# A change to a kernel

A Trainium2 kernel in Tile for eight cores. Each change is traced through the code before it is run; then its result is given, and at the end why.

## The inputs

From the reference program:

~~~python
kernel_name = 'mk_seq_preln_d1_jaxref_r2_aa6592'
_drawn_inputs = setup_float32
def setup_float32(seed: int=0):
    np.random.seed(seed)
    _w = jnp.asarray
    def _L0_attn_setup():
        import jax, jax.numpy as jnp
        import numpy as np
        BATCH, SEQ, D_MODEL = (4, 1024, 512)
        D_STATE, D_CONV = (16, 4)
        def _silu(u):
            return u * jax.nn.sigmoid(u)
        key = jax.random.key(0)
        ks = jax.random.split(key, 6)
        s = 0.02
        x = jax.random.normal(ks[0], (BATCH, SEQ, D_MODEL), jnp.float32)
        in_proj_w = jax.random.normal(ks[1], (2 * D_MODEL, D_MODEL), jnp.float32) * s
        conv_w = jax.random.normal(ks[2], (D_MODEL, D_CONV), jnp.float32) * s
        conv_b = jax.random.normal(ks[3], (D_MODEL,), jnp.float32) * s
        x_proj_w = jax.random.normal(ks[4], (2 * D_STATE + 1, D_MODEL), jnp.float32) * s
        A_log = jnp.log(jnp.broadcast_to(jnp.arange(1, D_STATE + 1, dtype=jnp.float32), (D_MODEL, D_STATE)))
        D_param = jnp.ones((D_MODEL,), jnp.float32)
        out_proj_w = jax.random.normal(ks[5], (D_MODEL, D_MODEL), jnp.float32) * s
        return {'x': x, 'in_proj_w': in_proj_w, 'conv_w': conv_w, 'conv_b': conv_b, 'x_proj_w': x_proj_w, 'A_log': A_log, 'D_param': D_param, 'out_proj_w': out_proj_w}
    _L0_attn_in = _L0_attn_setup()
    def _L0_ffn_setup():
        import jax, jax.numpy as jnp
        import numpy as np
        TOP_K = 2
        EPS = 1e-10
        key = jax.random.key(0)
        k1, k2, k3, k4 = jax.random.split(key, 4)
        B, S, H, E = (4, 1024, 512, 8)
        tokens = jax.random.normal(k1, (B, S, H), dtype=jnp.float32)
        router_w = jax.random.normal(k2, (E, H), dtype=jnp.float32) * (1.0 / np.sqrt(H))
        router_b = jax.random.normal(k3, (E,), dtype=jnp.float32) * 0.01
        expert_weights = jax.random.normal(k4, (E, H, H), dtype=jnp.float32) * (1.0 / np.sqrt(H))
        return {'tokens': tokens, 'router_w': router_w, 'router_b': router_b, 'expert_weights': expert_weights}
    _L0_ffn_in = _L0_ffn_setup()
    _d = {'L0_attn_x': _L0_attn_in['x'], 'L0_attn_in_proj_w': _L0_attn_in['in_proj_w'], 'L0_attn_conv_w': _L0_attn_in['conv_w'], 'L0_attn_conv_b': _L0_attn_in['conv_b'], 'L0_attn_x_proj_w': _L0_attn_in['x_proj_w'], 'L0_attn_A_log': _L0_attn_in['A_log'], 'L0_attn_D_param': _L0_attn_in['D_param'], 'L0_attn_out_proj_w': _L0_attn_in['out_proj_w'], 'L0_ffn_router_w': _L0_ffn_in['router_w'], 'L0_ffn_router_b': _L0_ffn_in['router_b'], 'L0_ffn_expert_weights': _L0_ffn_in['expert_weights']}
    _x0 = _d['L0_attn_x']
    _d['L0_attn_x'] = jax.random.normal(jax.random.fold_in(jax.random.key(0), 1), (8, 1024, 512), dtype=_x0.dtype)
    del _x0
    return _d
def setup_float32(seed=0):
    import zlib
    import numpy as np
    out = dict(_drawn_inputs(seed))
    spreads = {'L0_attn_D_param': (1.0, 0.6)}
    factors = {'L0_attn_in_proj_w': 2.886,
     'L0_attn_conv_w': 3.533,
     'L0_attn_conv_b': 3.38,
     'L0_attn_x_proj_w': 8.0,
     'L0_attn_A_log': 8.0,
     'L0_attn_out_proj_w': 2.727}
    for name, (base, spread) in spreads.items():
        noise = np.random.default_rng([zlib.crc32(name.encode()), seed]).standard_normal(out[name].shape)
        drawn = base * np.exp(spread * noise) if base else spread * noise
        out[name] = jnp.asarray(drawn.astype(out[name].dtype))
    for name, factor in factors.items():
        out[name] = (out[name] * factor).astype(out[name].dtype)
    return out
def setup_inputs():
    return {k: jnp.asarray(v).astype(jnp.bfloat16) for k, v in setup_float32(0).items()}
~~~

## The kernel

This version passes the check below.

~~~python
from contextlib import ExitStack
from concourse import mybir, bass
import concourse.tile as tile
from concourse.libnrt import PhysicalAddress, logical_to_physical_core_id, get_dma_mask_from_physical
BF = mybir.dt.bfloat16
F32 = mybir.dt.float32
U32 = mybir.dt.uint32
ALU = mybir.AluOpType
AF = mybir.ActivationFunctionType
ET = mybir.EngineType
L, D, NS, NE, DT = 1024, 512, 16, 8, 4
CHUNKS = [256, 384, 256, 128]
PIECES = [2, 3, 2, 1]
LA, LAG, NDBD, NH, STAG = 9, 8, 32, 6, 12
LM = max(CHUNKS)
LN_EPS = 1e-5
EPS = 1e-10
def input_shard_spec():
    return {"L0_attn_x": (("core_a", "core_b", "hbm"), None, None)}
def route(arm, r_src, r_dst):
    base = arm.logical - arm.logical % 8
    s = logical_to_physical_core_id(base + r_src, arm.node_id_4)
    d = logical_to_physical_core_id(base + r_dst, arm.node_id_4)
    pa = PhysicalAddress.from_phys(d, node_id=arm.node_id_4)
    return pa, get_dma_mask_from_physical(s, d)
class Streams:
    def __init__(self):
        self.items = []
    def add(self, gen, delay=1):
        self.items.append([gen, delay])
    def tick(self):
        for it in list(self.items):
            it[1] -= 1
            if it[1] <= 0:
                try:
                    it[1] = next(it[0]) or 1
                except StopIteration:
                    self.items.remove(it)
    def drain(self, n=2000):
        while self.items:
            self.tick()
            n -= 1
            assert n, "streams stuck"
class Banks:
    def __init__(self, pool):
        self.pool, self.tags, self.live = pool, ["mm"], 0
    def free(self):
        return self.live < 2 * len(self.tags)
    def take(self, shape, dtype=F32):
        self.live += 1
        tag = self.tags[0]
        self.tags = self.tags[1:] + [tag]
        return self.pool.tile(shape, dtype, name=tag, tag=tag, bufs=2)
    def drop(self):
        self.live -= 1
def kernel(tc, ins, outs):
    nc = tc.nc
    V, A, P, T, S = nc.vector, nc.scalar, nc.gpsimd, nc.tensor, nc.sync
    x_in = ins["L0_attn_x"]
    out = outs[0]
    NCH = len(CHUNKS)
    NL = L // 128
    starts = [sum(CHUNKS[:i]) for i in range(NCH)]
    with (
        tc.sbuf_pool(name="const", bufs=1) as cp,
        tc.sbuf_pool(name="work", bufs=1) as wp,
        tc.psum_pool(name="psum", bufs=1) as pp,
        tc.tile_pool(name="dram", bufs=1, space=bass.MemoryType.DRAM) as dp,
    ):
        def w_tile(shape, dtype, name, bufs):
            return wp.tile(shape, dtype, name=name, tag=name, bufs=bufs)
        resp = [cp.tile([128, n, D], BF, name=f"x{i}") for i, n in enumerate(PIECES)]
        xt = res = [resp[i][:, j] for i, n in enumerate(PIECES) for j in range(n)]
        win = cp.tile([128, DT, 2 * D], BF, name="win")
        cw = cp.tile([128, DT, 4], BF, name="cw")
        cb = cp.tile([128, DT], BF, name="cb")
        alog = cp.tile([128, DT, NS], BF, name="alog")
        dpar = cp.tile([128, DT], BF, name="dpar")
        wxr = cp.tile([33, D], BF, name="wxr")
        wo = cp.tile([128, DT, D], BF, name="wo")
        rwr = cp.tile([NE, D], BF, name="rwr")
        rb = cp.tile([1, NE], BF, name="rb")
        wexp = cp.tile([128, NE, DT, D], BF, name="wexp")
        ident = cp.tile([128, 128], BF, name="ident")
        identf = cp.tile([128, 128], F32, name="identf")
        ones = cp.tile([128, 128], BF, name="ones")
        epst = cp.tile([128, 1], F32, name="epst")
        iota = cp.tile([128, 2, NE], F32, name="iota")
        carry = cp.tile([128, DT, NS], BF, name="carry")
        cbf = cp.tile([128, DT], F32, name="cbf")
        nega = cp.tile([128, DT, NS], F32, name="nega")
        cdiag = cp.tile([128, DT, 4, 128], BF, name="cdiag")
        ddiag = cp.tile([128, DT, 128], BF, name="ddiag")
        wx = cp.tile([128, DT, 33], BF, name="wx")
        rw = cp.tile([128, DT, NE], BF, name="rw")
        mhi = cp.tile([128, DT, NE], BF, name="mhi")
        mlo = cp.tile([128, DT, NE], BF, name="mlo")
        srep = cp.tile([128, NE], F32, name="srep")
        rbrep = cp.tile([128, NE], F32, name="rbrep")
        xrh = cp.tile([128, NL, NE], BF, name="xrh")
        xrl = cp.tile([128, NL, NE], BF, name="xrl")
        xs = cp.tile([128, DT, 4 + LM], BF, name="xs")
        banks = Banks(pp)
        bg = Streams()
        st = [dict() for _ in CHUNKS]
        live = {}
        x2live, kpos, moeq = [0], [0], [0]
        def load_x(t):
            S.dma_start(out=xt[t], in_=x_in[0, t * 128:(t + 1) * 128, :])
        def early_loads():
            for t in range(CHUNKS[0] // 128):
                load_x(t)
            S.dma_start_transpose(win[:, :, 0:D], ins["L0_attn_in_proj_w"][0:D, :])
            S.dma_start(out=wxr[:], in_=ins["L0_attn_x_proj_w"][:, :])
            S.dma_start(out=cw[:], in_=ins["L0_attn_conv_w"].rearrange("(t p) k -> p t k", p=128))
            with nc.allow_non_contiguous_dma(reason="small per-channel vectors"):
                S.dma_start(out=cb[:], in_=ins["L0_attn_conv_b"].rearrange("(t p) -> p t", p=128))
                S.dma_start(out=dpar[:], in_=ins["L0_attn_D_param"].rearrange("(t p) -> p t", p=128))
            S.dma_start(out=alog[:], in_=ins["L0_attn_A_log"].rearrange("(t p) n -> p t n", p=128))
            S.dma_start_transpose(win[:, :, D:2 * D], ins["L0_attn_in_proj_w"][D:2 * D, :])
            for t in range(CHUNKS[0] // 128, NL):
                load_x(t)
        lt = {}
        def late_loads():
            S.dma_start_transpose(wo[:], ins["L0_attn_out_proj_w"][:, :])
            lt["won"] = w_tile([128, DT, D], BF, "xe", 3)
            S.dma_start(out=lt["won"][:], in_=ins["L0_attn_out_proj_w"].rearrange("(t p) d -> p t d", p=128))
            S.dma_start(out=rwr[:], in_=ins["L0_ffn_router_w"][:, :])
            S.dma_start(out=rb[:], in_=ins["L0_ffn_router_b"].rearrange("(o e) -> o e", o=1))
            for h in range(2):
                lt["xT", h] = w_tile([128, DT, L // 2], BF, "xe", 3)
                S.dma_start_transpose(lt["xT", h][:], x_in[0, h * (L // 2):(h + 1) * (L // 2), :])
            for e in range(NE):
                S.dma_start(out=wexp[:, e], in_=ins["L0_ffn_expert_weights"][e].rearrange("(t p) d -> p t d", p=128))
        def early_consts():
            A.preload_act_table_set("natural_log_exp_and_others")
            P.memset(ident[:], 0.0)
            P.affine_select(out=ident[:], in_=ident[:], compare_op=ALU.not_equal, fill=1.0, base=0,
                            pattern=[[-1, 128]], channel_multiplier=1)
            P.memset(epst[:], LN_EPS)
            P.memset(ones[:], 1.0)
            P.memset(xs[:, :, 0:4], 0.0)
            for e in range(NE):
                P.memset(iota[:, :, e:e + 1], float(e))
            P.tensor_copy(identf[:], ident[:])
        def diag_consts():
            for dt in range(DT):
                P.affine_select(out=cdiag[:, dt], in_=cw[:, dt].unsqueeze(2).to_broadcast([128, 4, 128]),
                                compare_op=ALU.is_equal, fill=0.0, base=0, pattern=[[0, 4], [-1, 128]], channel_multiplier=1)
            P.affine_select(out=ddiag[:], in_=dpar[:].unsqueeze(2).to_broadcast([128, DT, 128]),
                            compare_op=ALU.is_equal, fill=0.0, base=0, pattern=[[0, DT], [-1, 128]], channel_multiplier=1)
        spare = []
        def spin(n):
            for _ in range(0 if x2live[0] > CHUNKS[-1] // 128 else n):
                T.matmul(spare[-1], ident[:], ident[:], start=True, stop=True)
        def need_bank():
            while not banks.free():
                yield 1
        def setup_router():
            yield from need_bank()
            ps = banks.take([128, DT, NE], BF)
            for dt in range(DT):
                T.transpose(ps[:, dt], rwr[:, dt * 128:(dt + 1) * 128], ident[0:NE, 0:NE])
            yield 1
            A.copy(rw[:], ps[:])
            banks.drop()
            yield 2
            yield from need_bank()
            ps = banks.take([128, DT + 2, NE])
            for dt in range(DT):
                for ot in range(DT):
                    T.matmul(ps[:, dt], lt["won"][:, ot, dt * 128:(dt + 1) * 128], rw[:, ot], start=ot == 0, stop=ot == DT - 1)
            for dt in range(DT):
                T.matmul(ps[:, DT], ones[:], rw[:, dt], start=dt == 0, stop=dt == DT - 1)
            T.matmul(ps[:, DT + 1], ones[0:1, :], rb[:], start=True, stop=True)
            yield 2
            A.copy(mhi[:], ps[:, 0:DT])
            A.copy(srep[:], ps[:, DT])
            A.copy(rbrep[:], ps[:, DT + 1])
            yield 1
            V.tensor_tensor(mlo[:], ps[:, 0:DT], mhi[:], ALU.subtract)
            banks.drop()
            yield 1
            yield from need_bank()
            ps = banks.take([128, NL, NE])
            for t in range(NL):
                h, o = divmod(t, NL // 2)
                for dt in range(DT):
                    T.matmul(ps[:, t], lt["xT", h][:, dt, o * 128:(o + 1) * 128], rw[:, dt], start=dt == 0, stop=dt == DT - 1)
                if t % 2:
                    yield 1
            yield 1
            A.copy(xrh[:], ps[:])
            yield 2
            V.tensor_tensor(xrl[:], ps[:], xrh[:], ALU.subtract)
            banks.drop()
        def head(c):
            first = c == 0
            Lc, l0 = CHUNKS[c], starts[c]
            NT = Lc // 128
            s = st[c]
            mv = w_tile([128, NT, 2], F32, "mv", 2)
            r = w_tile([128, NT], F32, "rstd", 2)
            for t in range(NT):
                bs = w_tile([128, 6], F32, "bs", 4)
                V.bn_stats(bs[:], xt[l0 // 128 + t])
                V.bn_aggr(mv[:, t], bs[:])
                yield 1
            yield 1
            while live.get("hold"):
                yield 1
            A.activation(r[:], mv[:, :, 1], AF.Ln, bias=epst[:])
            A.activation(r[:], r[:], AF.Exp, scale=-0.5)
            if first:
                A.preload_act_table_set("silu_and_others")
            yield 1
            xnT = w_tile([128, DT, Lc], BF, "xnT", 1)
            tps, xns = {}, {}
            for t in range(NT + 2):
                if t < NT:
                    xns[t] = w_tile([128, D], BF, "xn", 3)
                    V.tensor_scalar(xns[t][:], xt[l0 // 128 + t], mv[:, t, 0:1], r[:, t:t + 1], ALU.subtract, ALU.mult)
                if 1 <= t <= NT:
                    yield from need_bank()
                    if first:
                        spin(8)
                    tps[t - 1] = banks.take([128, DT, 128], BF)
                    for dt in range(DT):
                        T.transpose(tps[t - 1][:, dt], xns[t - 1][:, dt * 128:(dt + 1) * 128], ident[:])
                if t >= 2:
                    (V.tensor_copy if first and t % 2 else A.copy)(xnT[:, :, (t - 2) * 128:(t - 1) * 128], tps[t - 2][:])
                    banks.drop()
                yield 1
            if first:
                V.tensor_copy(cbf[:], cb[:])
                ps = banks.take([128, DT, 64], BF)
                for dt in range(DT):
                    T.transpose(ps[:, dt, 0:33], wxr[:, dt * 128:(dt + 1) * 128], ident[0:33, 0:33])
                V.tensor_copy(wx[:], ps[:, :, 0:33])
                banks.drop()
            else:
                Lp = CHUNKS[c - 1]
                V.tensor_copy(xs[:, :, 0:4], xs[:, :, Lp:Lp + 4])
            pend = None
            def evac():
                et, ps = pend
                (V.tensor_copy if first and et % 2 else A.copy)(xs[:, et, 4:4 + Lc], ps[:])
                banks.drop()
            def proj(off):
                yield from need_bank()
                ps = banks.take([128, Lc])
                for dt in range(DT):
                    T.matmul(ps[:], win[:, dt, off:off + 128], xnT[:, dt], start=dt == 0, stop=dt == DT - 1)
                    if dt == 1 and not first:
                        yield 1
                return ps
            for et in range(DT):
                ps = yield from proj(et * 128)
                if pend:
                    evac()
                pend = (et, ps)
                yield 1
            evac()
            yield 1
            xc = s["xc"] = w_tile([128, DT, Lc], BF, "xc", 3)
            zs = s["zs"] = w_tile([128, DT, Lc], BF, "zs", 3)
            def conv(et):
                yield from need_bank()
                ps = banks.take([128, Lc])
                for k in range(4):
                    T.matmul(ps[:], cdiag[:, et, k], xs[:, et, 1 + k:1 + k + Lc], start=k == 0, stop=k == 3)
                A.activation(xc[:, et], ps[:], AF.Silu, bias=cbf[:, et:et + 1])
                banks.drop()
            def zproj(et):
                yield from need_bank()
                ps = banks.take([128, Lc])
                for dt in range(DT):
                    T.matmul(ps[:], win[:, dt, D + et * 128:D + (et + 1) * 128], xnT[:, dt], start=dt == 0, stop=dt == DT - 1)
                A.activation(zs[:, et], ps[:], AF.Silu)
                banks.drop()
            def silus(fs):
                while live.get("hold"):
                    yield 1
                live["hold"] = True
                A.preload_act_table_set("silu_and_others")
                for f in fs:
                    for et in range(DT):
                        yield from f(et)
                        yield 1
                A.preload_act_table_set("natural_log_exp_and_others")
                live["hold"] = False
            if first:
                for et in range(DT):
                    yield from conv(et)
                A.preload_act_table_set("natural_log_exp_and_others")
                s["zgate"] = lambda: silus([zproj])
            else:
                yield from silus([conv, zproj])
            yield 1
            yield from need_bank()
            pr = banks.take([128, NT, 33])
            for t in range(NT):
                for dt in range(DT):
                    T.matmul(pr[:, t], xc[:, dt, t * 128:(t + 1) * 128], wx[:, dt], start=dt == 0, stop=dt == DT - 1)
            yield 1
            sq, sa = w_tile([128, NT, 1], F32, "sq", 2), w_tile([128, NT, 1], F32, "sa", 2)
            A.activation(sa[:], pr[:, :, 32:33], AF.Abs)
            A.activation(sa[:], sa[:], AF.Exp, scale=-1.0)
            A.activation(sa[:], sa[:], AF.Ln, bias=1.0)
            yield 2
            yield from need_bank()
            pc = banks.take([NS, Lc])
            for dt in range(DT):
                T.matmul(pc[:], wx[:, dt, NS:2 * NS], xc[:, dt], start=dt == 0, stop=dt == DT - 1)
            yield 1
            V.scalar_tensor_tensor(sq[:], pr[:, :, 32:33], 0.0, sa[:], ALU.max, ALU.add)
            dB = s["dB"] = w_tile([128, NS, NT], BF, "dB", 3)
            V.tensor_tensor(dB[:].rearrange("p n t -> p t n"), pr[:, :, 0:NS], sq[:].to_broadcast([128, NT, NS]), ALU.mult)
            banks.drop()
            ct = w_tile([NS, Lc], BF, "ct", 1)
            A.copy(ct[:], pc[:])
            banks.drop()
            cd = dp.tile([NS, Lc], BF, name=f"cd{c}")
            S.dma_start(out=cd[:], in_=ct[:])
            s["cd"], s["crep"] = cd, []
            bg.add(dbd_stream(c))
            bg.add(crep_stream(c))
            if first:
                bg.tick()
            yield 1
            yield from need_bank()
            dr = banks.take([128, Lc])
            for t in range(NT):
                T.matmul(dr[:, t * 128:(t + 1) * 128], sq[:, t].to_broadcast([128, 128]), identf[:], start=True, stop=True)
            xcT = s["xcT"] = w_tile([128, NT, D], BF, "xcT", 3)
            s["yg"] = w_tile([128, DT, Lc], BF, "yg", 2)
            def xtr(t):
                ps = banks.take([128, DT, 128], BF)
                for dt in range(DT):
                    T.transpose(ps[:, dt], xc[:, dt, t * 128:(t + 1) * 128], ident[:])
                return ps
            def xcp(t, ps):
                (V.tensor_copy if first else A.copy)(xcT[:, t], ps[:].rearrange("p a b -> p (a b)"))
                banks.drop()
            if first:
                A.activation(nega[:], alog[:], AF.Exp)
                V.tensor_scalar(nega[:], nega[:], -1.0, None, ALU.mult)
            yield 1
            o = 0 if first else 1
            dl = s["dl"] = w_tile([128, o + Lc], F32, "dl", 3)
            if o:
                A.mul(dl[:, 0:1], epst[:], 0.0)
            A.copy(dl[:, o:o + Lc], dr[:])
            banks.drop()
            yield 1
            for t in range(NT):
                yield from need_bank()
                ps = xtr(t)
                yield 1
                xcp(t, ps)
            s["ready"] = True
        def crep_stream(c):
            s = st[c]
            for n in range(0, NS, 2):
                while c and live.get("crepfree", 0) <= (c - 1) * 8 + n // 2 - 2:
                    yield 1
                cr = w_tile([128, 2, CHUNKS[c]], BF, "crep", 10)
                for j in range(2):
                    S.dma_start(out=cr[:, j], in_=s["cd"][n + j:n + j + 1, :].to_broadcast([128, CHUNKS[c]]))
                s["crep"].append(cr)
                if c:
                    yield 1
            if c == 0:
                late_loads()
        def dbd_stream(c):
            s = st[c]
            s["dbd"] = {}
            NT = CHUNKS[c] // 128
            for n in range(NS):
                while c * NS + n - NDBD >= live.get("dbdfree", 0):
                    yield 1
                db = w_tile([128, NT, 128], BF, "dbd", NDBD)
                P.affine_select(out=db[:], in_=s["dB"][:, n, :].unsqueeze(2).to_broadcast([128, NT, 128]),
                                compare_op=ALU.is_equal, fill=0.0, base=0,
                                pattern=[[0, NT], [-1, 128]], channel_multiplier=1)
                s["dbd"][n] = db
                if n >= 5 or c:
                    left = 64 * c - kpos[0] - 6
                    yield max(1, min(4, left // (NS - n))) if c else 1
        KEYS = [(c, dt, n) for c in range(NCH) for dt in range(DT) for n in range(NS)]
        NK = len(KEYS)
        def bgen(k):
            if k >= NK:
                return
            c, dt, n = KEYS[k]
            s, Lc = st[c], CHUNKS[c]
            while n not in s["dbd"]:
                bg.tick()
            b = live["b", k] = pp.tile([128, 512], F32, name="b", tag="b", bufs=2)
            o = 1 if c else 0
            if c:
                T.matmul(b[:, 0:1], ident[:], carry[:, dt, n:n + 1], start=True, stop=True)
            for t in range(Lc // 128):
                T.matmul(b[:, o + t * 128:o + (t + 1) * 128], s["xcT"][:, t, dt * 128:(dt + 1) * 128], s["dbd"][n][:, t], start=True, stop=True)
            if c == 0 and not banks.live:
                spare[0] = b[:, 384:512]
                spin(1)
            if dt == DT - 1:
                live["dbdfree"] = c * NS + n + 1
        daq = []
        def da_flush():
            for _ in range(2):
                if daq and not live.get("hold"):
                    da(daq.pop(0))
        def da(k):
            if k >= NK:
                return
            c, dt, n = KEYS[k]
            W = CHUNKS[c] + (c > 0)
            dA = live["dA", k] = w_tile([128, W], F32, "dA", LA + 2)
            A.activation(dA[:], st[c]["dl"][:, 0:W], AF.Exp, scale=nega[:, dt, n:n + 1])
        def scan(k):
            c, dt, n = KEYS[k]
            Lc = CHUNKS[c]
            if n % 2 == 0:
                live["h", k // 2] = live["hs", k // 2] = w_tile([128, 2, Lc + (c > 0)], BF, "h", NH)
            h = live["h", k // 2]
            W = Lc + (c > 0)
            V.tensor_tensor_scan(h[:, n % 2], live.pop(("dA", k))[:], live.pop(("b", k))[:, 0:W], 0.0, ALU.mult, ALU.add)
        def save(k):
            c, dt, n = KEYS[k]
            if n % 2 and c < NCH - 1:
                A.copy(carry[:, dt, n - 1:n + 1], live["hs", k // 2][:, :, CHUNKS[c] - (c == 0)])
            live.pop(("hs", k // 2), None)
        def hmul(k):
            c, dt, n = KEYS[k]
            hc = live["hc", k // 2] = w_tile([128, 2, CHUNKS[c]], BF, "hc", NH)
            E = V if k == NK - 1 else P
            E.tensor_tensor(hc[:], live.pop(("h", k // 2))[:, :, (c > 0):], st[c]["crep"][n // 2][:], ALU.mult)
            if dt == DT - 1:
                live["crepfree"] = c * 8 + n // 2 + 1
        def ysum(k):
            if not 0 <= k < NK:
                return
            c, dt, n = KEYS[k]
            if n == 0:
                live["y", c, dt] = pp.tile([128, CHUNKS[c]], F32, name="y", tag="y", bufs=2)
                T.matmul(live["y", c, dt][:], ddiag[:, dt], st[c]["xc"][:, dt], start=True, stop=False)
            y = live["y", c, dt]
            T.matmul(y[:], ident[:], live["hc", k // 2][:, n % 2], start=False, stop=n == NS - 1)
            if n == NS - 1:
                live["gate"] = (c, dt)
        def gate():
            if "gate" in live:
                c, dt = live.pop("gate")
                V.tensor_tensor(st[c]["yg"][:, dt], live.pop(("y", c, dt))[:], st[c]["zs"][:, dt], ALU.mult)
                if dt == DT - 1:
                    bg.add(post(c), 2)
        def chain(c, t, tail):
            s = st[c]
            gt = starts[c] // 128 + t
            ts = slice(t * 128, (t + 1) * 128)
            sm = lambda n, name, d=F32: w_tile([128, n], d, name, 3)
            while x2live[0] >= 2 and not tail:
                yield 1
            x2live[0] += 1
            xtag = "y" if tail else "x2"
            x2 = pp.tile([128, D], F32, name=xtag, tag=xtag, bufs=2)
            T.matmul(x2[:], ident[:], xt[gt], start=True, stop=False)
            for dt in range(DT):
                T.matmul(x2[:], s["yg"][:, dt, ts], wo[:, dt], start=False, stop=dt == DT - 1)
            yield 1
            yield from need_bank()
            lg = banks.take([128, NE])
            T.matmul(lg[:], ident[:], xrh[:, gt], start=True, stop=False)
            T.matmul(lg[:], ident[:], xrl[:, gt], start=False, stop=False)
            for dt in range(DT):
                T.matmul(lg[:], s["yg"][:, dt, ts], mhi[:, dt], start=False, stop=False)
                T.matmul(lg[:], s["yg"][:, dt, ts], mlo[:, dt], start=False, stop=dt == DT - 1)
            if tail:
                spin(16)
            bs, mv = w_tile([128, 6], F32, "bs2", 3), sm(2, "mv2")
            V.bn_stats(bs[:], x2[:])
            V.bn_aggr(mv[:], bs[:])
            yield 1
            while live.get("hold"):
                yield 1
            r, nmr, lt1, lgs = sm(1, "r2"), sm(1, "nmr"), sm(NE, "lt1"), sm(NE, "lgs")
            A.activation(r[:], mv[:, 1:2], AF.Ln, bias=epst[:])
            V.scalar_tensor_tensor(lt1[:], srep[:], mv[:, 0:1], lg[:], ALU.mult, ALU.subtract, reverse1=True)
            banks.drop()
            A.activation(r[:], r[:], AF.Exp, scale=-0.5)
            yield 1
            V.scalar_tensor_tensor(nmr[:], mv[:, 0:1], -1.0, r[:], ALU.mult, ALU.mult)
            V.scalar_tensor_tensor(lgs[:], lt1[:], r[:], rbrep[:], ALU.mult, ALU.add)
            yield 1
            xn = w_tile([128, D], BF, "xn2", 2)
            A.activation(xn[:], x2[:], AF.Identity, bias=nmr[:], scale=r[:])
            m8, ix, negm = sm(8, "m8"), sm(8, "ix", U32), sm(1, "negm")
            V.max(m8[:], lgs[:])
            if tail:
                spin(12)
            yield 1
            A.mul(negm[:], m8[:, 0:1], -1.0)
            V.max_index(ix[:], m8[:], lgs[:])
            yield from need_bank()
            tp = banks.take([128, DT, 128], BF)
            for ht in range(DT):
                T.transpose(tp[:, ht], xn[:, ht * 128:(ht + 1) * 128], ident[:])
            while live.get("hold"):
                yield 1
            ex, sz, e2 = sm(NE, "ex"), sm(2, "sz"), sm(2, "e2")
            A.activation(ex[:], lgs[:], AF.Exp, bias=negm[:], accum_out=sz[:, 1:2])
            A.activation(e2[:], m8[:, 0:2], AF.Exp, bias=negm[:], accum_out=sz[:, 0:1])
            mk = w_tile([128, 2, NE], F32, "mk", 3)
            V.tensor_tensor(mk[:], iota[:], ix[:, 0:2].unsqueeze(2).to_broadcast([128, 2, NE]), ALU.is_equal)
            yield 1
            xnT = w_tile([128, DT, 128], BF, "xn2T", 2)
            A.copy(xnT[:], tp[:])
            banks.drop()
            s_, Z = sz[:, 0:1], sz[:, 1:2]
            dm, g, cc, cf = sm(2, "dm"), sm(1, "g"), sm(2, "cc2"), sm(NE, "cf", BF)
            V.scalar_tensor_tensor(dm[:, 0:1], Z, EPS, s_, ALU.mult, ALU.add)
            V.scalar_tensor_tensor(dm[:, 1:2], dm[:, 0:1], EPS, s_, ALU.mult, ALU.max)
            yield 1
            V.reciprocal(dm[:], dm[:])
            if tail:
                spin(12)
            V.tensor_scalar(g[:], dm[:, 0:1], s_, EPS, ALU.mult, ALU.mult)
            V.tensor_scalar(cc[:], e2[:], dm[:, 1:2], None, ALU.mult)
            yield 1
            V.scalar_tensor_tensor(cc[:], cc[:], g[:], cc[:], ALU.mult, ALU.add)
            V.tensor_tensor(mk[:], mk[:], cc[:].unsqueeze(2).to_broadcast([128, 2, NE]), ALU.mult)
            yield 1
            V.tensor_tensor(cf[:], mk[:, 0], mk[:, 1], ALU.add)
            yield 1
            cr = w_tile([128, NE, 128], BF, "cr", 2)
            def crmm(hf):
                ps = banks.take([128, 4, 128])
                for j in range(4):
                    e = hf * 4 + j
                    T.matmul(ps[:, j], cf[:, e:e + 1].to_broadcast([128, 128]), ident[:], start=True, stop=True)
                return ps
            xes = []
            bg.add(moe(c, t, x2, xes, tail), 1)
            for hf in range(2):
                yield from need_bank()
                ps = crmm(hf)
                yield 1
                A.copy(cr[:, hf * 4:(hf + 1) * 4], ps[:])
                banks.drop()
                xe = w_tile([128, 4, DT, 128], BF, "xe", 3)
                V.tensor_tensor(xe[:], xnT[:].unsqueeze(1).to_broadcast([128, 4, DT, 128]),
                                cr[:, hf * 4:(hf + 1) * 4].unsqueeze(2).to_broadcast([128, 4, DT, 128]), ALU.mult)
                xes.append(xe)
        def moe(c, t, x2, xes, tail):
            gt = starts[c] // 128 + t
            step = 4 if tail else 2
            while moeq[0] != gt:
                yield 1
            for i0 in range(0, NE * DT, step):
                while i0 // (4 * DT) >= len(xes):
                    yield 1
                for i in range(i0, i0 + step):
                    e, ht = divmod(i, DT)
                    T.matmul(x2[:], xes[e // 4][:, e % 4, ht], wexp[:, e, ht], start=False,
                             stop=i == NE * DT - 1, skip_group_check=True)
                yield 1
            moeq[0] += 1
            yield 1
            A.copy(res[gt], x2[:])
            x2live[0] -= 1
            i = next(i for i in range(len(PIECES)) if pstart[i] + PIECES[i] > gt)
            if gt == pstart[i] + PIECES[i] - 1:
                gather(i)
        def post(c):
            tail = c == NCH - 1
            if tail:
                spare.append(pp.tile([128, 128], F32, name="b", tag="b", bufs=2)[:])
            for t in range(CHUNKS[c] // 128):
                bg.add(chain(c, t, tail), 1 + t * (3 if tail else STAG))
            yield 1
        pstart = [sum(PIECES[:i]) for i in range(len(PIECES))]
        recv = [dp.tile([7, 128, n, D], BF, name=f"recv{i}") for i, n in enumerate(PIECES)]
        link = []
        def gather(i):
            cc = link[0]
            rows = slice(pstart[i] * 128, (pstart[i] + PIECES[i]) * 128)
            for arm in tc.SwitchCoreId([ET.Pool, ET.SP], n=128):
                rank = arm.logical % 8
                if rank:
                    pa, mask = route(arm, rank, 0)
                    cc.remote_dma(recv[i][rank - 1], resp[i][:], remote_sem=cc.sems[i],
                                  pid=pa.pnc, routing_id=pa.rid, dma_engine_mask=mask)
                else:
                    if i == 0:
                        cc.wait_entry_barrier(synchronizes=[])
                    S.dma_start(out=out[0, rows, :].rearrange("(t p) f -> p t f", p=128), in_=resp[i][:])
                    n = sum(bin(route(arm, r, 0)[1]).count("1") for r in range(1, 8))
                    cc.wait_inc(cc.sems[i], n, acquire=[recv[i][:]])
                    for r in range(7):
                        S.dma_start(out=out[r + 1, rows, :].rearrange("(t p) f -> p t f", p=128), in_=recv[i][r])
        with tc.manual_schedule(engines={ET.Activation, ET.DVE, ET.PE, ET.Pool, ET.SP}), ExitStack() as stack:
            early_loads()
            early_consts()
            spare.append(pp.tile([128, 128], F32, name="b", tag="b", bufs=2)[:])
            spin(44)
            diag_consts()
            banks.tags = ["mm", "x2", "y"]
            for _ in head(0):
                pass
            while banks.tags[0] != "mm":
                banks.tags = banks.tags[1:] + banks.tags[:1]
            banks.tags = ["mm"]
            def zg():
                yield from st[0]["zgate"]()
                s0done.append(1)
            s0done = []
            def heads():
                while not s0done:
                    yield 1
                for c in range(1, NCH):
                    while c > 2 and KEYS[min(kpos[0], NK - 1)][0] < c - 2:
                        yield 1
                    yield from head(c)
            bg.add(zg(), 12)
            bg.add(setup_router(), 16)
            bg.add(heads(), 15)
            bgen(0)
            for k in range(LA):
                da(k)
            for k in range(NK + LAG + 1):
                if k < NK:
                    c, dt, n = KEYS[k]
                    kpos[0] = k
                    if k == 48:
                        link.append(stack.enter_context(tc.collective(
                            replica_groups=[list(range(8))], shared_outs=[t[:] for t in recv], sems=len(PIECES))))
                    if k + LA < NK:
                        cl = KEYS[k + LA][0]
                        while not st[cl].get("ready"):
                            bg.tick()
                    bgen(k + 1)
                    daq.append(k + LA)
                    da_flush()
                    while ("dA", k) not in live:
                        bg.tick()
                        da_flush()
                    scan(k)
                    if k % 2 == 0 and k:
                        save(k - 1)
                    if n % 2 == 1:
                        hmul(k)
                ysum(k - LAG)
                gate()
                if k < NK + 2:
                    bg.tick()
            bg.drain()
~~~

## The check

Each version is built for the chip and then run in the instruction-level simulator with its race detector on. The run must end, and the outputs must be finite and agree with the reference within bounds. A version can fail by a data race, a semaphore race, a deadlock, NaN or inf, wrong values, a read of memory that it has not written, or a refusal by the build. The simulator fills memory that was never written with NaN and refuses most reads of bytes that still belong to an earlier tile. Tile gives a tile its slot at its first write; tiles of one tag take their slots in the order in which the code first writes them, while other ready work may be reordered; a deadlock over slots is found when the kernel is built. The race detector takes semaphore waits and drains, with what follows from them, as order. Queue order serves between TensorE's matmuls and transposes, except in the row-tile case below; on another engine it does not order a compute instruction's write after an earlier compute instruction's read, whatever the distance. It also counts as data races, when nothing orders them, two engines on one PSUM bank and 32-partition quadrant, reads included; two matmuls from different row tiles of one tiling mode into one bank and quadrant; and two Pool instructions in which different Q7 cores both read or both write the same 16 partitions, the cores being counted from each operand's start partition. A wait on an engine's compute instruction covers its earlier compute instructions. Most reads of SBUF or PSUM bytes last written under another tensor's name are refused, padding included.

## Change 1, to the kernel above

~~~diff
--- before.py
+++ after.py
@@ -9,8 +9,8 @@
 AF = mybir.ActivationFunctionType
 ET = mybir.EngineType
 L, D, NS, NE, DT = 1024, 512, 16, 8, 4
-CHUNKS = [256, 384, 256, 128]
-PIECES = [2, 3, 2, 1]
+CHUNKS = [384, 384, 256]
+PIECES = [3, 3, 1, 1]
 LA, LAG, NDBD, NH, STAG = 9, 8, 32, 6, 12
 LM = max(CHUNKS)
 LN_EPS = 1e-5
@@ -479,6 +479,7 @@
                 T.matmul(lg[:], s["yg"][:, dt, ts], mlo[:, dt], start=False, stop=dt == DT - 1)
             if tail:
                 spin(16)
+            yield 2
             bs, mv = w_tile([128, 6], F32, "bs2", 3), sm(2, "mv2")
             V.bn_stats(bs[:], x2[:])
             V.bn_aggr(mv[:], bs[:])
@@ -513,11 +514,12 @@
             A.activation(ex[:], lgs[:], AF.Exp, bias=negm[:], accum_out=sz[:, 1:2])
             A.activation(e2[:], m8[:, 0:2], AF.Exp, bias=negm[:], accum_out=sz[:, 0:1])
             mk = w_tile([128, 2, NE], F32, "mk", 3)
+            yield 1
             V.tensor_tensor(mk[:], iota[:], ix[:, 0:2].unsqueeze(2).to_broadcast([128, 2, NE]), ALU.is_equal)
-            yield 1
             xnT = w_tile([128, DT, 128], BF, "xn2T", 2)
             A.copy(xnT[:], tp[:])
             banks.drop()
+            yield 1
             s_, Z = sz[:, 0:1], sz[:, 1:2]
             dm, g, cc, cf = sm(2, "dm"), sm(1, "g"), sm(2, "cc2"), sm(NE, "cf", BF)
             V.scalar_tensor_tensor(dm[:, 0:1], Z, EPS, s_, ALU.mult, ALU.add)
@@ -549,6 +551,7 @@
                 yield 1
                 A.copy(cr[:, hf * 4:(hf + 1) * 4], ps[:])
                 banks.drop()
+                yield 1
                 xe = w_tile([128, 4, DT, 128], BF, "xe", 3)
                 V.tensor_tensor(xe[:], xnT[:].unsqueeze(1).to_broadcast([128, 4, DT, 128]),
                                 cr[:, hf * 4:(hf + 1) * 4].unsqueeze(2).to_broadcast([128, 4, DT, 128]), ALU.mult)
@@ -652,7 +655,9 @@
                     if n % 2 == 1:
                         hmul(k)
                 ysum(k - LAG)
-                gate()
+                if k % 16 != (NS - 1 + LAG) % 16 or k >= NK:
+                    if k % 16 == (NS + 1 + LAG) % 16 or k >= NK:
+                        gate()
                 if k < NK + 2:
                     bg.tick()
             bg.drain()
~~~

### Trace

1. Hunks in order.
 - `CHUNKS=[384,384,256]`, `PIECES=[3,3,1,1]`: NCH 3, NK 192, starts 0/384/768; touches every per-chunk tile, `x{i}`, `recv{i}`, and the tail, now two chains.
 - `yield 2` before `bs`: `lg` keeps an "mm" bank longer.
 - `yield 1` moved to before and after the mk multiply and xnT copy: schedule only.
 - `yield 1` between the `cr` copy and `xe`: tag "xe", 3 slots.
 - `gate()` only at some k: tags "y" and `yg`.

2. Shapes. Per-tag maxima come from a 384 chunk, which the old list also held, so SBUF does not grow. In `bgen` chunk 0 fills b columns 0:384 and `spare[0] = b[:, 384:512]` is disjoint; chunk 1 fills 0:385 of 512. The last state of chunk 0 is h index 383, of chunk 1 index 384, as `CHUNKS[c] - (c == 0)` gives. `xs[:, :, Lp:Lp + 4]` is 384:388, inside 4+LM=388 and holding the last inputs. All right.

3. Pieces: pstart=[0,3,6,7]; gathers fire at gt 2, 5, 6, 7, with four sems as before. `resp[i][:]` is fully rewritten by `A.copy(res[gt], x2[:])` before each gather. Pieces sum to 8. Closed.

4. Does the gate condition lose a gate? `live["gate"]` is set at k%16=7. (NS+1+LAG)%16=25%16=9, so the gate runs at k=25, 41, 57, 73, ..., 185. The last is set at k=199 (ysum(191)); 199>=NK, so it runs there. The next y is first written at k%16=8 in the second slot; the one after comes 14 iterations after the gate. Nothing is overwritten in `live`.

5. Ticks. zg runs at 12 to 16; head(1) starts at 16. The router holds one mm bank from 23 to 30, and head(1) stalls at its second transpose until 30. head(1) holds `hold` from 42 to 50. Iterations 42 to 49 use dA already issued nine ahead, so the `("dA", k)` loop does not stick. Ready(1) comes at tick 61, waited for at k=55; afterwards tick = k+6. head(2) starts at 61, with silus from 78 to 86.

6. Can two chains keep both mm banks while silus needs one? With the longer `lg` hold this is the danger: `while live.get("hold")` stands between take and drop. Chunk 0's gate at k=73 puts post at tick 81 and chains at 82, 94, 106. Chain 0 takes lg at 83 and checks at 86; `heads` precedes it in the list and sets `live["hold"] = False` at 86. Only one bank is kept during silus. Chain 1 starts after it, and NCH=3 leaves no later silus. At 89 and 90 the chain's tp and head's pr fill both banks; pc waits one tick until tp is copied. No cycle.

7. xe slots. Relative to its start a chain writes xe at 15 and 17; moe reads the first half at 15 to 22, the second at 23 to 30. Chain 1's xe are at 27 and 29 (one later under bank contention); its second takes the slot read until 22. Chain 2 waits on `x2live` until 33, so writes at 48 and 50 to slots last read at 30 and 38. Every releasing read is traced before the reusing write, so no in-order engine waits on its own future.

8. Tail. Chunk 1's chains start at 146, 158, 179. The tail gate at k=199 gives chains at about 203 and 206. Their two `y` tiles use slots freed by gates at 185 and 199. T0's xe come at 218 and 220, T1's at 221 and 223; with `step = 4` T0's first half is read at 218 to 221, before 223. moeq reaches 6 at 210, so moe T0 is not late. `spin(16)` at 204 sees x2live 2, not above 256//128, and writes the new b tile, whose slot scan(190) frees.

9. Other rings. `yg` of chunk 2 is first written at k=153, after chunk 0's last chain read it near tick 116. xc, zs, xcT, dl, dB have three slots for three chunks. `heads` no longer throttles (c>2 never holds), yet crep(2) waits for `crepfree` above 6+n//2; dbd(2) and crep(2) both reuse slots whose readers are traced.

10. Moved mk operations: ix, m8, iota are written before; `cc` follows. The PSUM page warns that engines on one bank and quadrant collide; x2, lg and tp are whole-bank tiles, and Tile orders their same-bank accesses. The extra ticks add no unsynchronised access.

11. Weighing: no fault survives. The riskiest access is the tail's fourth xe write, closed by `step = 4` draining T0's first half at 221; next is the lg hold against silus, closed by the release at 86. The forecast is a pass.

Verdict before the run: it passes the check (chance of passing: 85 in 100).

### Result

The version passed the check.

## Why change 1 passed

A near version deadlocked:

~~~text
concourse.bass_interp.DeadlockException: Deadlock detected!
Tile y_4257 (needed by I-4258, InstMatmult from kernel.py::469) is waiting for a slot of tag 'y' (without tag= or offset=, a tile's tag is its name) of pool 'psum' (bufs=2); all of that tag's slots are held by y_3867, y_4171.
If the tiles on a line above must be live at the same time, raise bufs= for their tag or give some of them another tag.
Core 0, ins I-4259, InstMatmult from kernel.py::471 deadlocked waiting for instruction I-4258, InstMatmult from kernel.py::469 to start in instruction I-4259
[cut]
~~~

From that version to this one:

~~~diff
--- before.py
+++ after.py
@@ -10,6 +10,6 @@
 ET = mybir.EngineType
 L, D, NS, NE, DT = 1024, 512, 16, 8, 4
-CHUNKS = [256, 384, 384]
-PIECES = [2, 3, 2, 1]
+CHUNKS = [384, 384, 256]
+PIECES = [3, 3, 1, 1]
 LA, LAG, NDBD, NH, STAG = 9, 8, 32, 6, 12
 LM = max(CHUNKS)
@@ -480,4 +480,5 @@
             if tail:
                 spin(16)
+            yield 2
             bs, mv = w_tile([128, 6], F32, "bs2", 3), sm(2, "mv2")
             V.bn_stats(bs[:], x2[:])
@@ -514,9 +515,10 @@
             A.activation(e2[:], m8[:, 0:2], AF.Exp, bias=negm[:], accum_out=sz[:, 0:1])
             mk = w_tile([128, 2, NE], F32, "mk", 3)
+            yield 1
             V.tensor_tensor(mk[:], iota[:], ix[:, 0:2].unsqueeze(2).to_broadcast([128, 2, NE]), ALU.is_equal)
-            yield 1
             xnT = w_tile([128, DT, 128], BF, "xn2T", 2)
             A.copy(xnT[:], tp[:])
             banks.drop()
+            yield 1
             s_, Z = sz[:, 0:1], sz[:, 1:2]
             dm, g, cc, cf = sm(2, "dm"), sm(1, "g"), sm(2, "cc2"), sm(NE, "cf", BF)
@@ -550,4 +552,5 @@
                 A.copy(cr[:, hf * 4:(hf + 1) * 4], ps[:])
                 banks.drop()
+                yield 1
                 xe = w_tile([128, 4, DT, 128], BF, "xe", 3)
                 V.tensor_tensor(xe[:], xnT[:].unsqueeze(1).to_broadcast([128, 4, DT, 128]),
@@ -653,5 +656,7 @@
                         hmul(k)
                 ysum(k - LAG)
-                gate()
+                if k % 16 != (NS - 1 + LAG) % 16 or k >= NK:
+                    if k % 16 == (NS + 1 + LAG) % 16 or k >= NK:
+                        gate()
                 if k < NK + 2:
                     bg.tick()
~~~

The place most easily broken is the tail's "y" ring. Tail chains skip the wait in `while x2live[0] >= 2 and not tail` and take `x2` under `xtag = "y" if tail else "x2"` with `bufs=2`. The bound on them is therefore the number of 128-row tiles in the last chunk. `CHUNKS = [384, 384, 256]` makes that two: their slots come from the last two `y` tiles, which the gates at k=185 and k=199 free before either chain is traced.

The near version's `CHUNKS = [256, 384, 384]` gives three tail chains, spaced by `t * 3` ticks. The third writes `x2` six ticks after the first. Matmuls are traced in that order under `tc.manual_schedule`. The first slot is freed only after the first chain's moe matmuls and `A.copy(res[gt], x2[:])`, and those matmuls stand later on TensorE than the third chain's blocked matmul. That is the cycle.

The message names I-4258 waiting for tag 'y'. Counting the tiles and instructions traced from the second chain's `x2` to the third's in the near version gives 86, which is 4257 minus 4171. So y_4171 is the second chain's accumulator, and y_3867 likely the first's. The deciding rule, two slots against three live tiles, comes from the code and the message.

On a chip. No chip run of this version is shown, and a pass in the simulator leaves that open.

The trace in hindsight. The forecast was right. Step 8 decided it: two tail chains and "Their two `y` tiles use slots freed by gates at 185 and 199" is the count that the near version exceeds by one. Step 11 nevertheless ranks the fourth xe write and the `lg` hold as riskiest and leaves the "y" slots out.

False: step 4, "14 iterations after the gate". The gate at k=25 frees the slot that the `n == 0` write at k=40 takes, 15 iterations later. Step 1's "mk multiply" is the `ALU.is_equal` comparison.

The recounted ticks hold: the hold from 42 to 50, ready at 61, silus from 78 to 86, chain starts 146, 158, 179, then 203 and 206. The pass settles the slot doubts for xe, yg and the banks.

To carry over. When a change of chunk sizes alters the last chunk, count its tail chains against the slots of the tag they share; with the live-count wait skipped for the tail, more chains than slots puts a blocked matmul ahead of the matmuls that would free its slot.
